# A change to a kernel

A Trainium2 kernel in Tile for eight cores. Each change is traced through the code before it is run; then its result is given, and at the end why.

## The inputs

From the reference program:

~~~python
kernel_name = 'mk_decoder_preln_d1_seqx_r2_029c3d'
~~~

The reference program's inputs, by name, type and shape, before any split over the cores:

~~~text
x: bfloat16 [4, 1024, 512]
ctx_1024: bfloat16 [4, 1024, 512]
L0_attn_Wqkv: bfloat16 [512, 1536]
L0_attn_bqkv: bfloat16 [1536]
L0_attn_Wout: bfloat16 [512, 512]
L0_attn_bout: bfloat16 [512]
L0_xattn_wq: bfloat16 [512, 512]
L0_xattn_bq: bfloat16 [512]
L0_xattn_wk: bfloat16 [512, 512]
L0_xattn_bk: bfloat16 [512]
L0_xattn_wv: bfloat16 [512, 512]
L0_xattn_bv: bfloat16 [512]
L0_xattn_wo: bfloat16 [512, 512]
L0_xattn_bo: bfloat16 [512]
L0_xattn_pos_bias: bfloat16 [1024, 1024]
L0_xattn_gamma: bfloat16 [512]
L0_xattn_beta: bfloat16 [512]
L0_xattn_w1: bfloat16 [512, 2048]
L0_xattn_b1: bfloat16 [2048]
L0_xattn_w2: bfloat16 [2048, 512]
L0_xattn_b2: bfloat16 [512]
L0_ffn_w1: bfloat16 [2048, 512]
L0_ffn_conv_w: bfloat16 [2048, 1, 3]
L0_ffn_conv_b: bfloat16 [2048]
L0_ffn_w2: bfloat16 [512, 2048]
~~~

## The kernel

This version passes the check below. Parts that the changes do not touch are left out, as marked.

~~~python
import math
import numpy as np
import concourse.tile as tile
from concourse import mybir, bass
from concourse.masks import make_identity
from concourse.libnrt import PhysicalAddress, get_dma_mask_from_physical, logical_to_physical_core_id
AF = mybir.ActivationFunctionType
ALU = mybir.AluOpType
AX = mybir.AxisListType
BF = mybir.dt.bfloat16
F16 = mybir.dt.float16
F32 = mybir.dt.float32
E = mybir.EngineType
G8 = [list(range(8))]
# ... lines 15 to 54 left out
    def tile(self, shape, dt, name, tag=None, bufs=1):
        tag = tag or name
        return self.pool.tile(list(shape), dt, name=name, tag=tag, bufs=bufs, offset=self.AT[tag])
def weave(chains, skew):
    n = max(len(c) for c in chains) + skew * (len(chains) - 1)
    for t in range(n):
        for a, c in enumerate(chains):
            i = t - skew * a
            if 0 <= i < len(c) and c[i] is not None:
                c[i]()
def kernel(tc, ins, outs):
    with tc.manual_schedule(engines={E.PE, E.Activation, E.DVE, E.Pool}):
        _body(tc, ins, outs)
def _body(tc, ins, outs):
# ... lines 69 to 71 left out
    pe, dve, act, pool, sp = nc.tensor, nc.vector, nc.scalar, nc.gpsimd, nc.sync
    alib_d = nc.inline_tensor(_alibi_table().astype(ml_dtypes.bfloat16), name="alibi_tab")
    core_d = nc.inline_tensor(_core_table(), name="core_tab")
    hf_sp = sp.partition_id() % 2
    def mm(out, lhsT, rhs, start, stop, **kw):
        pe.matmul(out, lhsT=lhsT, rhs=rhs, start=start, stop=stop, skip_group_check=True, **kw)
    def p2p(cc, out, in_, sem, arm, rank):
        lg = arm.logical
        ph = logical_to_physical_core_id(lg - lg % 8 + rank, arm.node_id_4)
        tgt = PhysicalAddress.from_phys(ph, node_id=arm.node_id_4)
        cc.remote_dma(out, in_, remote_sem=sem, pid=tgt.pnc, routing_id=tgt.rid,
                      dma_engine_mask=get_dma_mask_from_physical(int(arm) % 128, ph))
    with ExitStack() as top:
        cp = top.enter_context(tc.sbuf_pool(name="const", bufs=1))
        rp0 = top.enter_context(tc.sbuf_pool(name="rp0", bufs=1, side="right"))
        midst = ExitStack()
        mp = midst.enter_context(tc.sbuf_pool(name="mid", bufs=1, side="right"))
        st_s = ExitStack()
        stp = st_s.enter_context(tc.sbuf_pool(name="start", bufs=1, side="right"))
        pa = ExitStack()
        ap_ = pa.enter_context(tc.sbuf_pool(name="attn", bufs=1))
        psa = ExitStack()
        psA = _Banks(psa.enter_context(tc.psum_pool(name="psA", bufs=1)))
# ... lines 95 to 105 left out
        for g in range(4):
            sp.dma_start(out=x_t[:, g, :], in_=xv[:, g, :])
        wqkv = stp.tile([128, 4, 1536], BF, name="wqkv")
        wqkv_v = ins["L0_attn_Wqkv"].rearrange("(c p) n -> p c n", p=128)
        for j in (1, 0, 2):
            sp.dma_start(out=wqkv[:, :, 512 * j:512 * j + 512], in_=wqkv_v[:, :, 512 * j:512 * j + 512])
# ... lines 112 to 119 left out
        sp.dma_start(out=w1n[:], in_=ins["L0_ffn_w1"].rearrange("(a p) d -> p a d", p=128))
        w2n = mp.tile([128, 4, 256], BF, name="w2n")
        sp.dma_start(out=w2n[:], in_=ins["L0_ffn_w2"].rearrange("(a p) d -> p a d", p=128))
        al = []
        def load_al(hp):
            t = ap_.tile([128, 2, 896], BF, name="al", bufs=4)
            src = bass.AP(alib_d[:].tensor, 1024 * 2 * hp, [[1, 128], [1024, 2], [1, 896]])
            sp.dma_start(out=t[:], in_=src)
# ... lines 128 to 131 left out
        sp.dma_start(out=ctab[:].rearrange("p (o k) -> p o k", o=1), in_=core_d[:].rearrange("h p k -> p h k")[:, bass.ds(hf_sp, 1), :])
# ... lines 133 to 135 left out
        sp.dma_start(out=wout[:], in_=ins["L0_attn_Wout"].rearrange("(c p) n -> p c n", p=128))
        pw = mp.tile([128, 4, 3, 128], BF, name="pw")
        pbv = ins["L0_xattn_pos_bias"]
        sp.dma_start(out=pw[:, 0, 0, :], in_=pbv[0:128, 384:512])
        sp.dma_start(out=pw[:, 3, 2, :], in_=pbv[384:512, 512:640])
        for a in range(4):
            lo, hi = max(a - 1, 0), min(a + 1, 3)
            sp.dma_start(out=pw[:, a, lo - a + 1:hi - a + 2, :],
                         in_=pbv[128 * a:128 * a + 128, bass.ds(hf_sp * 512 + 128 * lo, 128 * (hi - lo + 1))])
        xw = {}
        for nm in ("wk", "wq", "wv"):
            xw[nm] = mp.tile([128, 4, 512], BF, name="x_" + nm)
            sp.dma_start(out=xw[nm][:], in_=ins["L0_xattn_" + nm].rearrange("(c p) n -> p c n", p=128))
        ctxt = mp.tile([128, 4, 512], BF, name="ctxt")
        sp.dma_start(out=ctxt[:], in_=ins["ctx_1024"][0].rearrange("(g p) d -> p g d", p=128))
        rows = cp.tile([1, 2, 512], BF, name="rows")
        for k, nm in enumerate(("L0_xattn_b2", "L0_xattn_bv")):
            sp.dma_start(out=rows[:, k, :], in_=ins[nm].rearrange("(o n) -> o n", o=1))
        bo_b = cp.tile([128, 2, 512], BF, name="bo_b")
        for k in range(2):
            sp.dma_start(out=bo_b[:, k, :], in_=ins[("L0_attn_bout", "L0_xattn_bo")[k]].rearrange("(o n) -> o n", o=1).broadcast_to([128, 512]))
        gb_b = cp.tile([128, 2, 512], BF, name="gb_b")
        for k, nm in enumerate(("gamma", "beta")):
            sp.dma_start(out=gb_b[:, k, :], in_=ins["L0_xattn_" + nm].rearrange("(o n) -> o n", o=1).broadcast_to([128, 512]))
# ... lines 160 to 173 left out
        def ln_small(src, tag, nb=True):
# ... lines 175 to 181 left out
            def s3():
                d["ve"] = cp.tile([128, 1], F32, name="ve", bufs=4)
                dve.tensor_scalar(d["ve"][:], d["mv"][:, 1:2], EPS, None, ALU.add)
# ... lines 185 to 195 left out
        def ln1_chain(g):
            d, ch = ln_small(lambda: x_t[:, g, :], "a", nb=False)
            def norm():
                d["xn"] = stp.tile([128, 512], BF, name="xn", bufs=2)
                dve.tensor_scalar(d["xn"][:], x_t[:, g, :], d["mv"][:, 0:1], d["rs"][:], ALU.subtract, ALU.mult)
            def tp():
# ... lines 202 to 204 left out
            def ev():
                act.copy(xnT[:, :, 128 * g:128 * g + 128], d["pt"][:])
            return ch[:3] + [None, norm, tp, ev]
        weave([ln1_chain(g) for g in range(4)], 2)
# ... lines 209 to 214 left out
        def proj(kind, j):
            d = {}
            def a(c0):
                def f():
                    if c0 == 0:
                        d["ps"] = psA.tile([128, 512], F32, name="ps", tag="mm", bufs=2)
                    for c in (c0, c0 + 1):
                        if kind == "v":
                            mm(d["ps"][:], xnT[:, c, 128 * j:128 * j + 128], wqkv[:, c, 1024:1536], c == 0, c == 3)
                        else:
                            o = 512 if kind == "k" else 0
                            mm(d["ps"][:], wqkv[:, c, o + 128 * j:o + 128 * j + 128], xnT[:, c, :], c == 0, c == 3)
                return f
            def e():
                if kind == "v":
                    dve.tensor_copy(vpo[:, j, :, 0:32], d["ps"][:].rearrange("p (h d) -> p h d", h=NH))
                else:
                    o, dst = (4, kTo) if kind == "k" else (0, qT)
                    if kind == "q" and j == 0:
                        act.activation(dst[:, j, :], d["ps"][:], AF.Identity, bias=bqk[:, o + j:o + j + 1])
                    else:
                        dve.tensor_scalar(dst[:, j, :], d["ps"][:], bqk[:, o + j:o + j + 1], None, ALU.add)
# ... lines 237 to 244 left out
        with tc.collective(replica_groups=G8, shared_outs=[wsg[:]], sems=1, stream="s0") as cc:
            inc = cc.remote_dma_broadcast_einops(wsg[:], wsum[:], remote_sem=cc.sems[0], repeat="R p f -> S p R f")
            cc.wait_inc(cc.sems[0], inc, acquire=[wsg[:]])
# ... lines 248 to 261 left out
        def xch(part):
            def f():
                js = slice(2 * part, 2 * part + 2)
                outs_ = [kTr[:, js, :]] + ([vpr[:]] if part == 0 else [])
                with tc.collective(replica_groups=G8, shared_outs=outs_, sems=2, stream="kv%d" % part) as cc:
                    for arm in tc.SwitchCoreId([E.Pool]):
                        r = arm.logical % 8
                        p2p(cc, kTr[:, js, :], kTo[:, js, :], cc.sems[0], arm, r ^ 1)
                        if part == 0:
                            p2p(cc, vpr[:], vpo[:], cc.sems[1], arm, r ^ 1)
                    cc.wait_inc(cc.sems[0], 16, acquire=[kTr[:, js, :]])
                    if part == 0:
                        cc.wait_inc(cc.sems[1], 16, acquire=[vpr[:]])
# ... lines 275 to 282 left out
        w2q = cp.tile([128, 8, 2, 512], F16, name="w2q")
        noff = cp.tile([128, 128], F16, name="noff")
        pool.memset(noff[:], -1536.0)
        corr = cp.tile([128, 512], F32, name="corr")
        def corrf(i):
            def f():
                ps = bank()
                for k in range(8):
                    mm(ps[:], noff[:], w2q[:, 4 * i + k // 2, k % 2, :], k == 0, k == 7)
                if i == 0:
                    dve.tensor_copy(corr[:], ps[:])
                else:
                    dve.tensor_tensor(corr[:], corr[:], ps[:], ALU.add)
            return f
        wst = cp.tile([128, 2], F32, name="wst")
        wd = {}
        def wq0():
            dve.tensor_reduce(wst[:], wsg[:].rearrange("p r f -> p f r"), AX.X, ALU.add)
# ... lines 301 to 305 left out
        def wq2(k, part):
            def f():
                src = (w1n, w2n)[k][:].rearrange("p a b -> p (a b)")
                if part == 0:
                    wd[k] = mp.tile([128, 1024], F16, name="qt1", bufs=1)
                    dve.tensor_scalar(wd[k][:], src, winv[:, k:k + 1], 1536.0, ALU.mult, ALU.add)
                else:
                    dve.tensor_scalar(src, wd[k][:], 1536.0, -1.0, ALU.subtract, ALU.max)
                    dve.tensor_scalar(src, src, 1.0, None, ALU.min)
# ... lines 315 to 318 left out
                def f():
                    if i == 0:
                        d["pt"] = psA.tile([128, 8, 128], BF, name="ptw", tag="mm", bufs=2)
                    for n in range(4 * i, 4 * i + 4):
                        src = w1n[:, n % 2, 128 * (n // 2):128 * (n // 2) + 128] if k == 0 else w2n[:, n % 4, 128 * (n // 4):128 * (n // 4) + 128]
                        pe.transpose(d["pt"][:, n, :], src, ident[:])
# ... lines 325 to 329 left out
        def wbc():
            with tc.collective(replica_groups=G8, shared_outs=[w1q[:], w2q[:]], sems=1, stream="s1") as cc:
                i1 = cc.remote_dma_broadcast_einops(w1q[:], w1s[:], remote_sem=cc.sems[0], repeat="R p a f -> S p a R f")
                i2 = cc.remote_dma_broadcast_einops(w2q[:], w2s[:], remote_sem=cc.sems[0], repeat="R p a f -> S p R a f")
                cc.wait_inc(cc.sems[0], i1 + i2, acquire=[w1q[:], w2q[:]])
        gk = ctab[:, 98:162].rearrange("p (a h) -> p a h", a=4)
        fq = ctab[:, 34:98].rearrange("p (a h) -> p a h", a=4)
        def vsc(g):
            pool.tensor_tensor(vps[:, g, :, :], vpr[:, g, :, :], gk[:, g, :].unsqueeze(2).broadcast_to([128, NH, 33]), ALU.mult)
# ... lines 339 to 349 left out
            def f():
                dve.tensor_reduce(wmx[:, a:a + 1], pw[:, a, :, :].rearrange("p n j -> p (n j)"), AX.X, ALU.max)
            return f
        def ew2b():
            dve.tensor_scalar(wmx[:], wmx[:], 0.0, -1.0, ALU.max, ALU.mult)
            act.activation(cc_t[:], wmx[:], AF.Exp)
        ew2 = [ew2_(0), ew2_(1), ew2_(2), ew2_(3), ew2b]
        def ew3(a):
            def f():
                act.activation(pw[:, a, :, :], pw[:, a, :, :], AF.Exp, bias=wmx[:, a:a + 1])
                if a == 0:
                    pool.tensor_scalar(pw[:, 0, 0, :], pw[:, 0, 0, :], ctab[:, 0:1], None, ALU.mult)
                if a == 3:
                    pool.tensor_scalar(pw[:, 3, 2, :], pw[:, 3, 2, :], ctab[:, 1:2], None, ALU.mult)
# ... lines 364 to 366 left out
            def f():
                d["pt"] = psA.tile([128, 3, 128], BF, name="pt3", tag="mm", bufs=2)
                for n in range(3):
                    pe.transpose(d["pt"][:, n, :], pw[:, a, n, :], ident[:])
# ... lines 371 to 375 left out
        def ew5a():
            dve.tensor_tensor(c8[:], ctab[:, 2:34].rearrange("p (a b) -> p a b", a=4), cc_t[:].unsqueeze(2).broadcast_to([128, 4, 8]), ALU.mult)
# ... lines 378 to 386 left out
            def f():
                dve.tensor_scalar(dcv[:, i // 3, i % 3, :], ident[:], convwf[:, i % 3, i // 3:i // 3 + 1], None, ALU.mult)
# ... lines 389 to 424 left out
        def aot(c):
            d = {}
            def f():
                d["pt"] = psA.tile([128, 4, 128], BF, name="pta", tag="mm", bufs=2)
                for a in range(4):
                    pe.transpose(d["pt"][:, a, :], ao[:, a, 128 * c:128 * c + 128], ident[:])
            def e():
                dve.tensor_scalar(aoT[:, c, :], d["pt"][:].rearrange("p a t -> p (a t)"), vcol[:, 8 + c:9 + c], None, ALU.add)
            return [f, e]
        def pv(i):
# ... lines 435 to 441 left out
            if g == 3:
# ... lines 443 to 445 left out
                else:
                    os_ = oss[hp]
                    tmp = ap_.tile([128, 4, 2, 33], F32, name="tmp", bufs=2)
                    dve.tensor_tensor(tmp[:], acc[:], fq[:, :, 2 * hp:2 * hp + 2].unsqueeze(3).broadcast_to([128, 4, 2, 33]), ALU.mult)
                    dve.tensor_tensor(os_[:], os_[:], tmp[:], ALU.add)
                    rc = ap_.tile([128, 4, 2], F32, name="rc", bufs=2)
                    dve.reciprocal(rc[:], os_[:, :, :, 32])
                    dve.tensor_tensor(ao[:, :, 64 * hp:64 * hp + 64].rearrange("p a (r d) -> p a r d", r=2), os_[:, :, :, 0:32],
                                      rc[:].unsqueeze(3).broadcast_to([128, 4, 2, 32]), ALU.mult)
# ... lines 455 to 464 left out
        def g_b():
            with nc.allow_low_precision("one term"):
                dve.tensor_reduce(bones[:], ident[:].rearrange("p (b j) -> p b j", b=4), AX.X, ALU.add)
        def g_sq(k, c):
            def f():
                src = (qT, kTo, kTr)[k]
                sqs[k, c] = ap_.tile([128, 512], BF, name="sqs", bufs=2)
                t = sqs[k, c]
                pool.tensor_tensor(t[:], src[:, c, :], src[:, c, :], ALU.mult)
            return f
        def g_fd(k, c):
            def f():
                t = sqs[k, c]
                dve.tensor_tensor(t[:, 0:256], t[:, 0:256], t[:, 256:512], ALU.max)
                sqf[k, c] = ap_.tile([128, 128], BF, name="sqf", bufs=4)
                dve.tensor_tensor(sqf[k, c][:], t[:, 0:128], t[:, 128:256], ALU.max)
            return f
        def g_mm(k, c):
            def f():
                ps = psA.tile([4, 128], F32, name="psg", tag="mm", bufs=2)
                mm(ps[:], bones[:], sqf[k, c][:], True, True)
                dve.tensor_reduce(gm_[:, k, c:c + 1], ps[:], AX.X, ALU.max)
            return f
        def g_v():
# ... lines 489 to 494 left out
            dve.tensor_reduce(gd["s"][:], b[:], AX.X, ALU.add)
        def g_w():
            ps = psA.tile([1, 1], F32, name="psv", tag="mm", bufs=2)
            mm(ps[:], onesf[0:4, 0:1], gd["s"][:], True, True)
            dve.tensor_scalar(vi[:], ps[:], 16.0, None, ALU.add)
        at(20, g_b)
        for a in range(4):
            at(27 + 2 * a, lambda a=a: pool.tensor_tensor(x_t[:, a, :], x_t[:, a, :], bo_b[:, 0, :], ALU.add))
# ... lines 503 to 509 left out
        def exact_attention():
# ... lines 511 to 516 left out
            with tc.For_i(0, 4, 1) as a:
                dve.tensor_copy(dist[:, 0, :], base[:])
                dve.tensor_scalar(dist[:, 1, :], base[:], sh[:], None, ALU.add)
                for sd in range(2):
                    dve.scalar_tensor_tensor(dist[:, sd, :], dist[:, sd, :], -1.0, dist[:, sd, :], ALU.mult, ALU.max)
                dve.tensor_scalar(base[:], base[:], 128.0, None, ALU.add)
                with tc.For_i(0, 4, 1) as j:
# ... lines 524 to 533 left out
                    for h in range(4):
# ... lines 535 to 540 left out
                        for sd in range(2):
                            dve.scalar_tensor_tensor(th[sd][:], dist[:, sd, :], slj[:, h:h + 1], sc[sd][:], ALU.mult, ALU.add)
# ... lines 543 to 546 left out
                        for sd in range(2):
                            act.activation(p_[:, 4 * sd:4 * sd + 4, :].rearrange("p n k -> p (n k)"), th[sd][:], AF.Exp, bias=m_[:, 2:3], scale=isq)
# ... lines 549 to 564 left out
        for i, (hp, sd, g) in enumerate(steps):
# ... lines 566 to 572 left out
            act.activation(pr[:], sc[:], AF.Exp, scale=isq)
# ... lines 574 to 583 left out
            if i == 10:
                st_s.close()
# ... lines 586 to 600 left out
        pa.close()
        late = top.enter_context(tc.sbuf_pool(name="late", bufs=1, reuse_waits="tile"))
        bk = [psA, 2]
        def bank(shape=(128, 512), dt=F32):
            return bk[0].tile(list(shape), dt, name="mmb", tag="mm", bufs=bk[1])
        wst_ = ExitStack()
        wp = wst_.enter_context(tc.sbuf_pool(name="wp", bufs=1, reuse_waits="tile"))
        af_s = ExitStack()
        bp = af_s.enter_context(tc.sbuf_pool(name="aft", bufs=1, reuse_waits="tile"))
        x1 = late.tile([128, 4, 512], F32, name="x1")
        x2 = late.tile([128, 4, 512], F32, name="x2")
        xqT = late.tile([128, 4, 512], BF, name="xqT")
        wo = wp.tile([128, 4, 512], BF, name="wo")
        sp.dma_start(out=wo[:], in_=ins["L0_xattn_wo"].rearrange("(c p) n -> p c n", p=128))
        w1 = wp.tile([128, 4, 2048], BF, name="w1")
        sp.dma_start(out=w1[:], in_=ins["L0_xattn_w1"].rearrange("(c p) n -> p c n", p=128))
        emN = wp.tile([128, 4, 512], BF, name="emN")
        embT = mp.tile([128, 4, 512], BF, name="embT")
        def op_chain(a):
            ts = slice(128 * a, 128 * a + 128)
            d = {}
            d["ps"] = ops[a]
            e, ch = ln_small(lambda: d["ps"][:], "b")
            def m0():
                for c in range(4):
                    mm(d["ps"][:], aoT[:, c, ts], wout[:, c, :], False, c == 3)
            def cpx():
                act.copy(x1[:, a, :], d["ps"][:])
            def norm():
                e["xn"] = bp.tile([128, 512], BF, name="xnb", bufs=2)
                act.activation(e["xn"][:], d["ps"][:], AF.Identity, bias=e["nb"][:], scale=e["rs"][:])
            def em():
                dve.tensor_tensor(emN[:, a, :], e["xn"][:], ctxt[:, a, :], ALU.add)
            def tp():
                e["pt"] = bank((128, 4, 128), BF)
                for c in range(4):
                    pe.transpose(e["pt"][:, c, :], emN[:, a, 128 * c:128 * c + 128], ident[:])
            def ev():
                act.copy(embT[:, :, ts], e["pt"][:])
            return [m0, lambda: (cpx(), ch[0]()), ch[1], ch[2], ch[3], norm, em, tp, ev]
        opc = [op_chain(a) for a in range(4)]
        pt3 = bank((128, 4, 128), BF)
        for a in range(4):
            pe.transpose(pt3[:, a, :], ao[:, a, 384:512], ident[:])
        act.activation(aoT[:, 3, 0:256], pt3[:, 0:2, :].rearrange("p a t -> p (a t)"), AF.Identity, bias=vcol[:, 11:12])
        dve.tensor_scalar(aoT[:, 3, 256:512], pt3[:, 2:4, :].rearrange("p a t -> p (a t)"), vcol[:, 11:12], None, ALU.add)
        weave(opc + [[None, corrf(0)]], 1)
        psa.close()
        bk[:] = [top.enter_context(tc.psum_pool(name="psB", bufs=1, reuse_waits="tile")), 8]
        kmx = cp.tile([128, 4], F32, name="kmx")
        kmr = cp.tile([128, 4], F32, name="kmr")
        kps = [bank() for m in range(4)]
        for h in range(2):
            hs_ = slice(256 * h, 256 * h + 256)
            for m in range(4):
                for c in range(4):
                    mm(kps[m][:, hs_], xw["wk"][:, c, 128 * m:128 * m + 128], embT[:, c, hs_], h == 0 and c == 0, c == 3)
                if h == 1:
                    dve.tensor_reduce(kmx[:, m:m + 1], kps[m][:], AX.X, ALU.max)
        with tc.collective(replica_groups=G8, shared_outs=[kmr[:]], sems=1, stream="s2") as cc:
            for arm in tc.SwitchCoreId([E.Pool]):
                p2p(cc, kmr[:], kmx[:], cc.sems[0], arm, (arm.logical % 8) ^ 1)
            cc.wait_inc(cc.sems[0], 16, acquire=[kmr[:]])
        sg = bp.tile([128, 4, 512], BF, name="sg")
        bqh = cp.tile([128, 4], F32, name="bqh")
        dve.tensor_scalar(bqh[:], bqx, 0.5, None, ALU.mult)
        oneh = bp.tile([128, 4, 4], BF, name="oneh")
        dve.memset(oneh[:], 0.0)
        for b in range(4):
            dve.memset(oneh[:, b, b:b + 1], 1.0)
        xe = bp.tile([128, 4, 2, 512], BF, name="xe")
        xh = bp.tile([128, 2, 2, 512], BF, name="xh")
        pool.memset(xh[:], 0.0)
        s8 = bp.tile([8, 2, 512], BF, name="s8")
        for m in range(4):
            ps = bank()
            for c in range(4):
                mm(ps[:], xw["wq"][:, c, 128 * m:128 * m + 128], embT[:, c, :], c == 0, c == 3)
            act.activation(sg[:, m, :], ps[:], AF.Tanh, bias=bqh[:, m:m + 1], scale=0.5)
            dve.tensor_scalar(sg[:, m, :], sg[:, m, :], 0.5, 0.5, ALU.mult, ALU.add)
        BO = (0, 3, 1, 2)
        pvs = {}
        for b in BO:
            ps = pvs[b] = bank()
            for c in range(4):
                mm(ps[:], embT[:, c, 128 * b:128 * b + 128], xw["wv"][:, c, :], c == 0, False)
            mm(ps[:], ones_row[:], rows[:, 1, :], False, True)
        km = cp.tile([128, 4], F32, name="km")
        dve.tensor_tensor(km[:], kmx[:], kmr[:], ALU.max)
        dve.tensor_scalar(km[:], km[:], -1.0, None, ALU.mult)
        ekT = bp.tile([128, 4, 512], BF, name="ekT")
        for m in range(4):
            act.activation(ekT[:, m, :], kps[m][:], AF.Exp, bias=km[:, m:m + 1])
        spb = None
        pte = {}
        for b in BO:
            pte[b] = bank((128, 4, 128), BF)
            for m in range(4):
                pe.transpose(pte[b][:, m, :], ekT[:, m, 128 * b:128 * b + 128], ident[:])
            src = pte[b][:].rearrange("p m t -> p (m t)")
            act.copy(xe[:, b, 1, :], src)
            dve.tensor_tensor(xe[:, b, 0, :], xe[:, b, 1, :], pvs[b][:], ALU.mult)
        with tc.collective(replica_groups=G8, shared_outs=[xh[:]], sems=1, stream="s3") as cc:
            for arm in tc.SwitchCoreId([E.Pool]):
                r = arm.logical % 8
                if r % 2 == 0:
                    p2p(cc, xh[:, 0, :, :], xe[:, 3, :, :], cc.sems[0], arm, r ^ 1)
                else:
                    p2p(cc, xh[:, 1, :, :], xe[:, 0, :, :], cc.sems[0], arm, r ^ 1)
            cc.wait_inc(cc.sems[0], 16, acquire=[xh[:]])
        spb = [bank((4, 512)) for _ in range(2)]
        for i, b in enumerate(BO):
            for k in range(2):
                mm(spb[k][:], oneh[:, b, :], xe[:, b, k, :], i == 0, i == 3)
        act.copy(s8[0:4, 0, :], spb[0][:])
        act.copy(s8[0:4, 1, :], spb[1][:])
        with tc.collective(replica_groups=G8, shared_outs=[s8[4:8, :, :]], sems=1, stream="s3b") as cc:
            for arm in tc.SwitchCoreId([E.Pool]):
                r = arm.logical % 8
                p2p(cc, s8[4:8, :, :], s8[0:4, :, :], cc.sems[0], arm, r ^ 1)
            cc.wait_inc(cc.sems[0], 16, acquire=[s8[4:8, :, :]])
        for a in range(4):
            pool.tensor_tensor(emN[:, a, :], emN[:, a, :], bo_b[:, 1, :], ALU.add)
        for a in range(4):
            pool.tensor_tensor(x1[:, a, :], x1[:, a, :], gb_b[:, 1, :], ALU.add)
        nd = {}
        for k in (1, 0):
            for m in range(4):
                ps = nd[m, k] = bank()
                ms = slice(128 * m, 128 * m + 128)
                for b in range(4):
# ... lines 732 to 738 stand in the diff
                ms = slice(128 * m, 128 * m + 128)
                mm(ps[:, 0:128], xh[:, 0, k, ms], ewT[:, 0, 2, :], False, False)
                mm(ps[:, 384:512], xh[:, 1, k, ms], ewT[:, 5, 0, :], False, False)
                mm(ps[:], s8[:, k, ms], cf8[:], False, True)
# ... lines 743 to 754 stand in the diff
                pe.transpose(pt[:, c, 128 * (a % 2):128 * (a % 2) + 128], src[:, 128 * c:128 * c + 128], ident[:])
        hp_ = {}
        def wo_chain(a):
            ts = slice(128 * a, 128 * a + 128)
            d = {}
            e, ch = ln_small(lambda: d["ps"][:], "c")
            def m0():
                ps = d["ps"] = bank()
                for c in range(4):
                    mm(ps[:], yT[:, c, ts], wo[:, c, :], c == 0, False)
                mm(ps[:], ident[:], emN[:, a, :], False, True)
            def norm():
                e["zn"] = wp.tile([128, 512], BF, name="zn", bufs=4)
                act.activation(e["zn"][:], d["ps"][:], AF.Identity, bias=e["nb"][:], scale=e["rs"][:])
            def tp():
                if a % 2 == 0:
                    hp_[a // 2] = bank((128, 4, 256), BF)
                half_t(e["zn"], hp_[a // 2], a)
            def ev():
                if a % 2 == 1:
                    pt = hp_[a // 2]
                    for c in range(4):
                        dst = aT[:, c, 256 * (a // 2):256 * (a // 2) + 256]
                        if c % 2 == 0:
# ... lines 779 to 786 stand in the diff
        fp1 = ff_s.enter_context(tc.sbuf_pool(name="ff1", bufs=1, reuse_waits="tile"))
        w2 = fp1.tile([128, 16, 512], BF, name="w2")
        sp.dma_start(out=w2[:], in_=ins["L0_xattn_w2"].rearrange("(c p) n -> p c n", p=128))
        h1T = fp1.tile([128, 16, 512], BF, name="h1T")
# ... lines 791 to 796 stand in the diff
                    for c in range(4):
                        mm(ps[:, 256 * k:256 * k + 256], w1[:, c, 128 * m:128 * m + 128], aT[:, c, hs_], k == 0 and c == 0, c == 3)
                m = 2 * m2
                for k in range(3):
                    dcvf(24 * h + 3 * m2 + k)()
                act.activation(h1T[:, m, hs_], ps[:, 0:256], AF.Relu, bias=b1_c[:, m:m + 1])
                dve.tensor_scalar(h1T[:, m + 1, hs_], ps[:, 256:512], b1_c[:, m + 1:m + 2], 0.0, ALU.add, ALU.max)
        hpq = {}
        s1536 = cp.tile([128, 1], F32, name="s1536")
        dve.memset(s1536[:], 1536.0)
        def sm1(nm, n=1):
            return cp.tile([128, n], F32, name=nm, bufs=4)
        def f1_chain(a):
            ts = slice(128 * a, 128 * a + 128)
            d = {}
            e, ch = ln_small(lambda: d["ps"][:], "d")
            e2, ch2 = ln_small(lambda: x2[:, a, :], "e", nb=False)
            def m0():
                ps = d["ps"] = bank()
                for c in range(16):
                    mm(ps[:], h1T[:, c, ts], w2[:, c, :], c == 0, False)
                mm(ps[:], ones_row[:], rows[:, 0, :], False, False)
                for c in range(4):
                    mm(ps[:, 128 * c:128 * c + 128], aT[:, c, ts], ident[:], False, c == 3)
            def norm():
                d["t1"] = fp1.tile([128, 512], BF, name="t1d", bufs=2)
                act.activation(d["t1"][:], d["ps"][:], AF.Identity, bias=e["nb"][:], scale=e["rs"][:])
            def gm():
                d["t2"] = fp1.tile([128, 512], BF, name="t2d", bufs=2)
                dve.tensor_tensor(d["t2"][:], d["t1"][:], gb_b[:, 0, :], ALU.mult)
            def ad():
                dve.tensor_tensor(x2[:, a, :], d["t2"][:], x1[:, a, :], ALU.add)
            def mx1():
                d["mx"] = sm1("mx", 2)
                dve.tensor_reduce(d["mx"][:, 0:1], x2[:, a, :], AX.X, ALU.max)
            def mx2():
                dve.tensor_reduce(d["mx"][:, 1:2], x2[:, a, :], AX.X, ALU.min)
            def dd():
                t = d["dd"] = sm1("dd", 2)
                dve.tensor_scalar(t[:], d["mx"][:], e2["mv"][:, 0:1], None, ALU.subtract)
                d["nm"] = sm1("smn")
                dve.tensor_scalar(d["nm"][:], e2["mv"][:, 0:1], -1.0, None, ALU.mult)
            def amx():
                t = d["dd"]
                d["am"] = sm1("am")
                dve.scalar_tensor_tensor(d["am"][:], t[:, 1:2], -1.0, t[:, 0:1], ALU.mult, ALU.max)
            def sc1_():
                d["t"] = sm1("ivt")
                dve.tensor_scalar(d["t"][:], d["am"][:], e2["rs"][:], 1e-5, ALU.mult, ALU.max)
            def sc2_():
                d["r"] = sm1("ivr")
                dve.reciprocal(d["r"][:], d["t"][:])
                d["iv"] = sm1("iv")
                dve.tensor_scalar(d["iv"][:], d["t"][:], 1.0 / 127.0, None, ALU.mult)
            def sc3_():
                d["s"] = sm1("sq")
                dve.scalar_tensor_tensor(d["s"][:], d["r"][:], 127.0, e2["rs"][:], ALU.mult, ALU.mult)
            def sc4_():
                d["b"] = sm1("sb")
                dve.tensor_scalar(d["b"][:], d["nm"][:], d["s"][:], 1536.0, ALU.mult, ALU.add)
            def q1():
                d["q16"] = fp1.tile([128, 512], F16, name="q16", bufs=3)
                act.activation(d["q16"][:], x2[:, a, :], AF.Identity, bias=d["b"][:], scale=d["s"][:])
            def q2():
                d["xq"] = fp1.tile([128, 512], BF, name="xq", bufs=4)
                dve.tensor_scalar(d["xq"][:], d["q16"][:], 1536.0, d["iv"][:], ALU.subtract, ALU.mult)
            def tp():
                if a % 2 == 0:
                    hpq[a // 2] = bank((128, 4, 256), BF)
                half_t(d["xq"], hpq[a // 2], a)
            def ev():
                if a % 2 == 1:
                    act.copy(xqT[:, :, 256 * (a // 2):256 * (a // 2) + 256], hpq[a // 2][:])
# ... lines 870 to 876 stand in the diff
        fq_s = ExitStack()
        fp0 = fq_s.enter_context(tc.sbuf_pool(name="ffnh", bufs=1, reuse_waits="tile", side="right"))
        hs = fp0.tile([128, 16, 514], BF, name="hs")
        def hmm(h, m0, m1):
            hs_ = slice(256 * h, 256 * h + 256)
            for m2 in range(m0, m1):
                ps = bank()
                for k in range(2):
                    m = 2 * m2 + k
                    for c in range(4):
                        mm(ps[:, 256 * k:256 * k + 256], w1q_l(c, m), xqT[:, c, hs_], k == 0 and c == 0, c == 3)
                dst = hs[:, 2 * m2:2 * m2 + 2, 1 + 256 * h:257 + 256 * h]
                src = ps[:].rearrange("p (k t) -> p k t", k=2)
                if m2 % 2:
# ... lines 891 to 900 stand in the diff
        dve.tensor_copy(edge[:, 0, :], xqT[:, :, 0])
        dve.tensor_copy(edge[:, 1, :], xqT[:, :, 511])
        with tc.collective(replica_groups=G8, shared_outs=[halr[:]], sems=1, stream="s4") as cc:
            for arm in tc.SwitchCoreId([E.Pool]):
                r = arm.logical % 8
                if r % 2 == 0:
                    p2p(cc, halr[:, 0, :], edge[:, 1, :], cc.sems[0], arm, r ^ 1)
# ... lines 908 to 921 stand in the diff
            for m in range(16):
                for c in range(4):
# ... lines 924 to 929 stand in the diff
            st = []
            def mmf(m2):
                def f():
                    ps = bank((128, 2, 256))
                    for k in range(2):
                        m = 2 * m2 + k
                        for t in range(3):
                            mm(ps[:, k, :], dcv[:, m, t, :], hs[:, m, 256 * h + t:256 * h + t + 256], k == 0 and t == 0, t == 2)
                    for k in range(2):
                        m = 2 * m2 + k
                        act.activation(slT[:, m, hs_], ps[:, k, :], AF.Silu, bias=convb_c[:, m:m + 1])
                return f
            def red(i):
                def f():
                    mx = fp.tile([128, 256], BF, name="mx", bufs=3)
                    dve.tensor_reduce(mx[:], slT[:, 4 * i:4 * i + 4, hs_].rearrange("p m t -> p t m"), AX.X, ALU.max, apply_absolute_value=True)
                    if i:
                        mn = fp.tile([128, 256], BF, name="mn", bufs=2)
                        dve.tensor_tensor(mn[:], d["mx"][:], mx[:], ALU.max)
                        mx = mn
                    d["mx"] = mx
                return f
            for m2 in range(8):
                st.append(mmf(m2))
                if m2 % 2:
                    st.append(red(m2 // 2))
            return st
        def scale1(h):
            d = D[h]
            pt = bank((128, 2, 128), BF)
            for n in range(2):
                pe.transpose(pt[:, n, :], d["mx"][:, 128 * n:128 * n + 128], ident[:])
            am = sm1("amf", 2)
            dve.tensor_reduce(am[:], pt[:], AX.X, ALU.max)
            iv = sm1("ivf", 2)
            dve.tensor_scalar(iv[:], am[:], 1e-5, 1.0 / 127.0, ALU.max, ALU.mult)
            sc1 = sm1("scf", 2)
            dve.reciprocal(sc1[:], iv[:])
            dg = d["dg"] = fp.tile([128, 2, 128], F32, name="dg", bufs=2)
            for n in range(2):
                dve.tensor_scalar(dg[:, n, :], ident32[:], sc1[:, n:n + 1], None, ALU.mult)
            osc = d["osc"] = sm1("osc", 2)
            dve.tensor_scalar(osc[:], iv[:], wmean[:, 1:2], None, ALU.mult)
        def scale2(h):
# ... lines 974 to 1066 stand in the diff
~~~

## The check

Each version is built for the chip and then run in the instruction-level simulator with its race detector on. The run must end, and the outputs must be finite and agree with the reference within bounds. A version can fail by a data race, a semaphore race, a deadlock, NaN or inf, wrong values, a read of memory that it has not written, or a refusal by the build. The simulator fills memory that was never written with NaN and refuses most reads of bytes that still belong to an earlier tile. Tile gives a tile its slot at its first write; tiles of one tag take their slots in the order in which the code first writes them, while other ready work may be reordered; a deadlock over slots is found when the kernel is built.

## Change 1, to the kernel above

~~~diff
--- before.py
+++ after.py
@@ -732,7 +732,9 @@
                     lo, hi = max(0, b - 1), min(3, b + 1)
                     mm(ps[:, 128 * lo:128 * hi + 128], xe[:, b, k, ms], ewT[:, b + 1, lo - b + 1:hi - b + 2, :].rearrange("p n t -> p (n t)"), b == 0, False)
         yT = bp.tile([128, 4, 512], BF, name="yT")
-        rds, tns = {}, {}
+        rds, tns, rdb = {}, {}, {}
+        def yTf(m):
+            dve.tensor_tensor(yT[:, m, :], tns[m][:], rdb[m][:], ALU.mult)
         for k in (1, 0):
             for m in range(4):
                 ps = nd[m, k]
@@ -743,12 +745,17 @@
                 if k == 1:
                     rds[m] = bp.tile([128, 512], F32, name="rd%d" % m)
                     act.activation(rds[m][:], ps[:], AF.Ln)
+                    if m == 3:
+                        for n in range(4):
+                            rdb[n] = bp.tile([128, 512], BF, name="rdb%d" % n)
+                            act.activation(rdb[n][:], rds[n][:], AF.Exp, scale=-1.0)
                 else:
                     tns[m] = bp.tile([128, 512], BF, name="tn%d" % m)
                     dve.tensor_tensor(tns[m][:], ps[:], sg[:, m, :], ALU.mult)
-        for m in range(4):
-            act.activation(rds[m][:], rds[m][:], AF.Exp, scale=-1.0)
-            dve.tensor_tensor(yT[:, m, :], tns[m][:], rds[m][:], ALU.mult)
+                    if m > 1:
+                        yTf(m - 2)
+        yTf(2)
+        yTf(3)
         aT = wp.tile([128, 4, 512], BF, name="aT")
         def half_t(src, pt, a):
             for c in range(4):
@@ -779,8 +786,13 @@
                             dve.tensor_scalar(dst, pt[:, c, :], gam_c[:, c:c + 1], bet_c[:, c:c + 1], ALU.mult, ALU.add)
                         else:
                             act.activation(dst, pt[:, c, :], AF.Identity, bias=bet_c[:, c:c + 1], scale=gam_c[:, c:c + 1])
-            return [m0, ch[0], ch[1], ch[2], ch[3], norm] + [None] * 10 + [tp, ev]
-        weave([wo_chain(a) for a in range(4)] + [[corrf(1)]], 4)
+            return [m0, ch[0], ch[1], ch[2], ch[3], norm], [tp, ev]
+        woc = [wo_chain(a) for a in range(4)]
+        corrf(1)()
+        weave([c[0] for c in woc], 4)
+        for a in (0, 1):
+            for f in woc[a][1]:
+                f()
         af_s.close()
         midst.close()
         ff_s = ExitStack()
@@ -791,6 +803,9 @@
         for h in range(2):
             hs_ = slice(256 * h, 256 * h + 256)
             for m2 in range(8):
+                if h == 0 and m2 in (4, 5):
+                    for f in woc[m2 - 2][1]:
+                        f()
                 ps = bank()
                 for k in range(2):
                     m = 2 * m2 + k
@@ -870,7 +885,7 @@
             c1 = [m0, ch[0], ch[1], ch[2], ch[3], norm, gm, ad, ch2[0], mx1, lambda: (ch2[1](), ch2[2]()), mx2, dd, amx, sc1_, sc2_, sc3_, sc4_, q1, q2]
             return c1, [tp, ev]
         chs = [f1_chain(a) for a in range(4)]
-        SK = 10
+        SK = 14
         weave([chs[a][0] + ([None] * (3 * SK + 2 - a * SK - len(chs[a][0])) + chs[a][1] if a < 2 else []) for a in range(4)], SK)
         def w1q_l(c, m):
             return w1q[:, c, m // 2, 128 * (m % 2):128 * (m % 2) + 128]
@@ -891,10 +906,11 @@
                     dve.tensor_scalar(dst, src, wmean[:, 0:1], None, ALU.mult)
                 else:
                     act.activation(dst, src, AF.Copy, scale=wmean[:, 0:1])
-        hmm(0, 0, 8)
+        hmm(0, 0, 6)
         for a in (2, 3):
             for f in chs[a][1]:
                 f()
+        hmm(0, 6, 8)
         halr = fp0.tile([128, 2, 4], BF, name="halr")
         dve.memset(halr[:], 0.0)
         edge = fp0.tile([128, 2, 4], BF, name="edge")
@@ -908,14 +924,7 @@
                 else:
                     p2p(cc, halr[:, 1, :], edge[:, 0, :], cc.sems[0], arm, r ^ 1)
             cc.wait_inc(cc.sems[0], 16, acquire=[halr[:]])
-        hmm(1, 0, 8)
-        ff_s.close()
-        wst_.close()
-        fp = top.enter_context(tc.sbuf_pool(name="ffn", bufs=1, reuse_waits="tile"))
         hal = fp0.tile([128, 4, 2], BF, name="hal")
-        outf = outs[0].rearrange("b s d -> (b s) d").rearrange("(r a p) d -> p r a d", r=8, p=128)
-        slT = fp.tile([128, 16, 512], BF, name="slT")
-        D = {}
         def halo():
             dve.tensor_copy(hal[:], halr[:].rearrange("p s c -> p c s"))
             psh = bank((128, 16, 2))
@@ -924,6 +933,15 @@
                     mm(psh[:, m, :], w1q_l(c, m), hal[:, c, :], m == 0 and c == 0, c == 3)
             dve.tensor_scalar(hs[:, :, 0], psh[:, :, 0], wmean[:, 0:1], None, ALU.mult)
             dve.tensor_scalar(hs[:, :, 513], psh[:, :, 1], wmean[:, 0:1], None, ALU.mult)
+        hmm(1, 0, 5)
+        halo()
+        hmm(1, 5, 8)
+        ff_s.close()
+        wst_.close()
+        fp = top.enter_context(tc.sbuf_pool(name="ffn", bufs=1, reuse_waits="tile"))
+        outf = outs[0].rearrange("b s d -> (b s) d").rearrange("(r a p) d -> p r a d", r=8, p=128)
+        slT = fp.tile([128, 16, 512], BF, name="slT")
+        D = {}
         def conv(h):
             d = D[h] = {}
             hs_ = slice(256 * h, 256 * h + 256)
@@ -974,93 +992,94 @@
             d = D[h]
             pb_ = bank((128, 256))
             mm(pb_[:], onesf[:], d["dg"][:].rearrange("p n t -> p (n t)"), True, True)
-            sB = d["sB"] = fp.tile([128, 256], F32, name="sB", bufs=2)
-            act.copy(sB[:], pb_[:])
+            d["sB"] = pb_
             d["q"] = fp.tile([128, 16, 256], F16, name="qT", bufs=2)
-        def quant(h, m2):
+        def qmul(h, m2):
             d = D[h]
-            t = fp.tile([128, 2, 256], F32, name="qt", bufs=3)
-            dve.tensor_tensor(t[:], slT[:, 2 * m2:2 * m2 + 2, 256 * h:256 * h + 256], d["sB"][:].unsqueeze(1).broadcast_to([128, 2, 256]), ALU.mult)
-            act.activation(d["q"][:, 2 * m2:2 * m2 + 2, :], t[:], AF.Identity, bias=s1536[:])
-        def qpool(h, m2):
+            t = d["t", m2] = fp.tile([128, 2, 256], F32, name="qp" if m2 > 4 else "qt", bufs=3 if m2 > 4 else 5)
+            (pool if m2 > 4 else dve).tensor_tensor(t[:], slT[:, 2 * m2:2 * m2 + 2, 256 * h:256 * h + 256], d["sB"][:].unsqueeze(1).broadcast_to([128, 2, 256]), ALU.mult)
+        def qadd(h, m2):
             d = D[h]
-            t = d["tp", m2] = fp.tile([128, 2, 256], F32, name="qp", bufs=3)
-            pool.tensor_tensor(t[:], slT[:, 2 * m2:2 * m2 + 2, 256 * h:256 * h + 256], d["sB"][:].unsqueeze(1).broadcast_to([128, 2, 256]), ALU.mult)
-        def qpool2(h, m2):
-            d = D[h]
-            act.activation(d["q"][:, 2 * m2:2 * m2 + 2, :], d["tp", m2][:], AF.Identity, bias=s1536[:])
-        def out_mm(h, n, m0=0, m1=16):
+            act.activation(d["q"][:, 2 * m2:2 * m2 + 2, :], d["t", m2][:], AF.Identity, bias=s1536[:])
+        def zz(h, n):
+            a = 2 * h + n
+            dve.scalar_tensor_tensor(x2[:, a, :], corr[:], D[h]["osc"][:, n:n + 1], x2[:, a, :], ALU.mult, ALU.add)
+        def out_mm(h, n, m0=0, m1=16, cs=slice(0, 512)):
             d = D[h]
             if m0 == 0:
-                d["o", n] = bank()
+                d["o", n, cs.start] = bank((128, cs.stop - cs.start))
             for m in range(m0, m1):
-                mm(d["o", n][:], d["q"][:, m, 128 * n:128 * n + 128], w2q[:, m // 2, m % 2, :], m == 0, m == 15)
-        def out_(h, n):
+                mm(d["o", n, cs.start][:], d["q"][:, m, 128 * n:128 * n + 128], w2q[:, m // 2, m % 2, cs], m == 0, m == 15)
+        def out_(h, n, cs=slice(0, 512)):
             d = D[h]
             a = 2 * h + n
-            o1 = fp.tile([128, 512], F32, name="o1", bufs=2)
-            dve.tensor_tensor(o1[:], d["o", n][:], corr[:], ALU.add)
-            ot = fp.tile([128, 512], BF, name="ot", bufs=4)
-            dve.scalar_tensor_tensor(ot[:], o1[:], d["osc"][:, n:n + 1], x2[:, a, :], ALU.mult, ALU.add)
+            sem = cc_o.sems[a + (cs.start > 0)]
+            ot = fp.tile([128, cs.stop - cs.start], BF, name="ot%d" % (cs.stop - cs.start), bufs=3)
+            dve.scalar_tensor_tensor(ot[:], d["o", n, cs.start][:], d["osc"][:, n:n + 1], x2[:, a, cs], ALU.mult, ALU.add)
             for arm in tc.SwitchCoreId([E.Pool, E.SP]):
                 r = arm.logical % 8
                 if r == 0:
                     lg = arm.logical
                     me = int(arm) % 128
                     n_in = sum(bin(get_dma_mask_from_physical(logical_to_physical_core_id(lg + q, arm.node_id_4), me)).count("1") for q in range(1, 8))
-                    sp.dma_start(out=outf[:, 0, a, :], in_=ot[:])
+                    sp.dma_start(out=outf[:, 0, a, cs], in_=ot[:])
                     if a == 0:
                         cc_o.wait_entry_barrier(synchronizes=[])
-                    cc_o.wait_inc(cc_o.sems[a], n_in, acquire=[og[:, a, :, :]])
-                    sp.dma_start(out=outf[:, 1:8, a, :], in_=og[:, a, 1:8, :])
+                    cc_o.wait_inc(sem, n_in, acquire=[og[:, a, :, cs]])
+                    sp.dma_start(out=outf[:, 1:8, a, cs], in_=og[:, a, 1:8, cs])
                 else:
-                    p2p(cc_o, og[:, a, r, :], ot[:], cc_o.sems[a], arm, 0)
-        halo()
+                    p2p(cc_o, og[:, a, r, cs], ot[:], sem, arm, 0)
         for f in conv(0):
             f()
         og = fp.tile([128, 4, 8, 512], BF, name="og")
-        with tc.collective(replica_groups=G8, shared_outs=[og[:]], sems=4, stream="o") as cc_o:
+        with tc.collective(replica_groups=G8, shared_outs=[og[:]], sems=5, stream="o") as cc_o:
             c1 = conv(1)
             c1[0]()
             c1[1]()
+            c1[3]()
             scale1(0)
+            c1[4]()
             c1[2]()
-            c1[3]()
-            c1[4]()
+            c1[6]()
             scale2(0)
+            for m2 in (5, 0, 6, 1, 7, 2):
+                qmul(0, m2)
+            c1[7]()
+            c1[9]()
+            c1[5]()
+            qmul(0, 3)
+            qmul(0, 4)
+            c1[10]()
+            c1[8]()
+            c1[11]()
+            for m2 in range(8):
+                qadd(0, m2)
+            out_mm(0, 0)
+            scale1(1)
+            out_mm(0, 1, 0, 8)
+            scale2(1)
+            qmul(1, 5)
+            qmul(1, 0)
+            qadd(1, 0)
+            qmul(1, 6)
+            qmul(1, 1)
+            qadd(1, 1)
+            zz(0, 0)
+            out_(0, 0)
+            qmul(1, 7)
+            for m2 in (2, 3, 4):
+                qmul(1, m2)
+                qadd(1, m2)
             for m2 in (5, 6, 7):
-                qpool(0, m2)
-            c1[5]()
-            dve_q = [lambda m2=m2: quant(0, m2) for m2 in range(5)]
-            c1[6]()
-            c1[7]()
-            c1[8]()
-            dve_q[0]()
-            c1[9]()
-            c1[10]()
-            dve_q[1]()
-            dve_q[2]()
-            c1[11]()
-            out_mm(0, 0, 0, 6)
-            scale1(1)
-            dve_q[3]()
-            dve_q[4]()
-            for m2 in (5, 6, 7):
-                qpool2(0, m2)
-            out_mm(0, 0, 6, 16)
-            scale2(1)
-            for m2 in (5, 6, 7):
-                qpool(1, m2)
-            out_mm(0, 1)
-            for m2 in range(4):
-                quant(1, m2)
-            out_(0, 0)
-            quant(1, 4)
-            for m2 in (5, 6, 7):
-                qpool2(1, m2)
+                qadd(1, m2)
+            out_mm(0, 1, 8, 16)
+            zz(0, 1)
             out_(0, 1)
+            zz(1, 0)
+            zz(1, 1)
             out_mm(1, 0)
             out_(1, 0)
-            out_mm(1, 1)
-            out_(1, 1)
+            for c in range(2):
+                out_mm(1, 1, 0, 16, slice(256 * c, 256 * c + 256))
+                out_(1, 1, slice(256 * c, 256 * c + 256))
         fq_s.close()
~~~

### Trace

1. Hunks in the diff's order.
   - Normaliser: new BF tiles `rdb0` to `rdb3` in `bp`. The Exp moves into the `k == 1` pass at `m == 3`, and `yTf(m)` multiplies `tns[m]` by `rdb[m]`.
   - `wo_chain` now returns two lists. `corrf(1)` runs alone, and the transposes for a = 0, 1 follow the weave.
   - In the first FFN loop, the transposes of a = 2, 3 run at `h == 0`, `m2` 4 and 5.
   - `SK` goes from 10 to 14.
   - `hmm(0, 0, 8)` is split at 6.
   - The call `halo()` moves up, between `hmm(1, 0, 5)` and `hmm(1, 5, 8)`, and `hal` now stands before both. The opening of `fp` stays after them.
   - `scale2` drops the SBUF tile `sB` and binds `d["sB"] = pb_`. `quant`, `qpool` and `qpool2` become `qmul` and `qadd`, with tags `qt` (5 buffers) and `qp` (3). `zz` folds `corr` into `x2`. `out_mm` and `out_` take a column slice, and there are 5 semaphores.
   - The tail schedule is rewritten.

2. Normaliser. At k = 1, m = 0..3 each write `rds[m]` with Ln. At m = 3 the loop over n reads `rds[0]` to `rds[3]`, all written by then, and writes `rdb[n]`. At k = 0, m = 2 calls `yTf(0)` and m = 3 calls `yTf(1)`, and `yTf(2)` and `yTf(3)` follow. `tns[m - 2]` exists at each call. Is `yT` allocated before use? Yes: `yT = bp.tile(...)` stands above. The growth in `bp` is 4 × 1 KiB; the total cannot be formed from the printed lines.

3. Banks here. `nd` takes 8 banks, 4 per k. `corrf(1)` then asks for a bank freed by the `rds` Ln reads of k = 1. Its matmuls read `w2q[:, 4 + k // 2, k % 2, :]` for k = 0..7, indices 4..7, inside 8. It adds into `corr`, which `corrf(0)` wrote in the earlier weave.

4. The wo chains. The weave runs m0 to `norm` for a = 0..3, and `zn` has `bufs=4`, so four tiles live together fit. After it, a = 0 takes `hp_[0]`, a = 1 fills the other half and `ev` writes `aT[:, c, 0:256]`. For h = 0 the FFN reads only `aT[:, c, 0:256]`, which is written. At m2 = 4 and 5, a = 2 and 3 fill `hp_[1]` and write `aT[:, c, 256:512]`, before h = 1 reads it. Does `af_s.close()` remove something the late part needs? `half_t` reads `zn` from `wp` and `aT` is in `wp`; `ident` is already used by the `pw` transposes long before, and `wst_` closes much later. This closes.

5. `SK = 14`. The padding for a = 0 is 3·14 + 2 − 0 − 20 = 24 and for a = 1 is 44 − 14 − 20 = 10, both non-negative. The transposes of a = 0 land at step 44, and a = 1's at 14 + 30 = 44. Within step 44 chain 0 is called before chain 1, so `hpq[0]` exists when a = 1 uses it. a = 1's `ev` at step 45 reads both halves.

6. `hmm` split. `hmm(0, ...)` reads `xqT[:, c, 0:256]`, filled from a = 0, 1. The transposes for a = 2, 3 run before `edge` reads column 511. `xq` has 4 buffers for 4 chains.

7. Halo. `hal` is written from `halr` after `cc.wait_inc(cc.sems[0], 16, acquire=[halr[:]])`. It writes `hs[:, :, 0]` and `hs[:, :, 513]`, while `hmm(1, ...)` writes columns 257..512, so they are disjoint. `psh` is 16 × 2 fp32, one bank. `conv(0)` comes after all of them.

8. Conv order. `conv(1)` returns 12 steps: 0, 1 matmul, 2 reduce, 3, 4, 5 reduce, 6, 7, 8 reduce, 9, 10, 11 reduce. The calls are 0, 1, 3, 4, 2, 6, 7, 9, 5, 10, 8, 11. Reduce 5 needs slices 4..7 from steps 3 and 4, reduce 8 needs 6 and 7, reduce 11 needs 9 and 10; each is issued earlier. Reduces run 2, 5, 8, 11, so the `if i:` chain stays valid.

9. The scale broadcast. `pb_ = bank((128, 256))` calls `bk[0].tile(...)`, and `bk[0]` is `top.enter_context(tc.psum_pool(name="psB", ...))`. So `pb_` is a PSUM tile. Formerly `act.copy(sB[:], pb_[:])` placed it in SBUF. That line is removed, and `d["sB"] = pb_` names the PSUM tile itself.

10. Who reads `d["sB"]`? `qmul` does: `(pool if m2 > 4 else dve).tensor_tensor(t[:], slT[...], d["sB"][:].unsqueeze(1).broadcast_to([128, 2, 256]), ALU.mult)`. For m2 = 0..4 VectorE reads one input from SBUF (`slT`) and one from PSUM. The Trainium skill's PSUM page allows VectorE at most one tensor input in PSUM, so this half is legal. For m2 = 5, 6, 7 the engine is `pool`.

11. Is the pool branch reached, and is `sB` rebound first? The tail calls `scale2(0)` and then `for m2 in (5, 0, 6, 1, 7, 2): qmul(0, m2)`. The first trip is m2 = 5 > 4, so `nc.gpsimd.tensor_tensor` takes `pb_` as its second input. No line between them copies `pb_` to SBUF or rebinds `d["sB"]`. The same follows for m2 = 6, 7 and for `qmul(1, 5)`, `qmul(1, 6)`, `qmul(1, 7)`: six instructions. The skill's PSUM page says GpSimd can never touch PSUM and that a GpSimd op with a PSUM operand fails the back end's verifier. The engine is written out as `pool`, not left for selection, so the operand is illegal on every schedule.

12. Remaining places: slots. `qmul(0, 0..4)` holds five `qt` and `qmul(0, 5..7)` three `qp`, which match `bufs`. The `qadd(0, m2)` calls precede the h = 1 tiles. `sB` of h = 0 holds one bank across `c1[7]`, `c1[9]`, `c1[10]`; eight banks suffice.

13. Output. `zz` gives x2 + corr·osc, then `out_` gives o·osc plus that, which equals (o + corr)·osc + x2. Each `zz(h, n)` precedes its `out_`. The semaphore index `a + (cs.start > 0)` is 0, 1, 2, 3 and then 4, within `sems=5`. The last two slices of a = 3 use separate semaphores and separate columns of `og`. `ot512` is used three times and `ot256` twice, with 3 buffers each.

14. Weighing. Data flow, halo timing, bank counts and semaphores close. The Pool read of the PSUM tile in step 11 is an operand the hardware does not allow, reached unconditionally while the kernel is built and met before any simulated run. The forecast is a refusal by the build.

Verdict before the run: the build refuses it (chance of passing: 2 in 100).

### Result

The version was refused by the build.

~~~text
ValueError: I-6881 (InstTensorTensor): ins[1], tensor 'mmb_6877', is in PSUM, which the Pool engine (nc.gpsimd) cannot read or write, and the compiler refuses it. Issue this instruction on nc.vector or nc.scalar, or give it a tensor in SBUF
~~~

## Trying a fix

Step 11 found this fault: ins[1], `mmb_6877`, is the bank `pb_` bound by `d["sB"] = pb_`, and I-6881 is a Pool multiply of `qmul`. Pool needs an SBUF copy of the scale, while VectorE may keep reading the bank, as the change intends.

~~~diff
--- before.py
+++ after.py
@@ -994,9 +994,11 @@
             mm(pb_[:], onesf[:], d["dg"][:].rearrange("p n t -> p (n t)"), True, True)
             d["sB"] = pb_
+            sP = d["sP"] = fp.tile([128, 256], F32, name="sP", bufs=1)
+            act.copy(sP[:], pb_[:])
             d["q"] = fp.tile([128, 16, 256], F16, name="qT", bufs=2)
         def qmul(h, m2):
             d = D[h]
             t = d["t", m2] = fp.tile([128, 2, 256], F32, name="qp" if m2 > 4 else "qt", bufs=3 if m2 > 4 else 5)
-            (pool if m2 > 4 else dve).tensor_tensor(t[:], slT[:, 2 * m2:2 * m2 + 2, 256 * h:256 * h + 256], d["sB"][:].unsqueeze(1).broadcast_to([128, 2, 256]), ALU.mult)
+            (pool if m2 > 4 else dve).tensor_tensor(t[:], slT[:, 2 * m2:2 * m2 + 2, 256 * h:256 * h + 256], d["sP" if m2 > 4 else "sB"][:].unsqueeze(1).broadcast_to([128, 2, 256]), ALU.mult)
         def qadd(h, m2):
             d = D[h]
~~~

All six Pool multiplies now read SBUF. The second `sP` waits for `qmul(0, 7)`, which is issued before `scale2(1)`, so one buffer cannot deadlock. The changed tags `qt`, `qp`, `ot512`, `ot256` and `sP` take 21.5 KiB, against 22 KiB before the change. A fault hidden behind the refusal remains possible, in the 4 KiB of `rdb` or in `gam_c` and `bet_c`, now read after `midst.close()`. Chance of passing: 80 in 100.

The patched version was refused by the build.

~~~text
ValueError: Not enough space for pool "aft" with 44.03125 kb per partition, max_allocated=0 in MemoryType.SB. There was 40.90625 kb per partition left
Pool allocated at kernel.py:609
~~~

### A second try, on top of the first

The Pool operand no longer appears; a fault that it hid now shows. Pool `aft` is `bp`. Per partition its printed tiles take: `xnb` 2 KiB, `sg` 4, `oneh` 0.03125, `xe` 8, `xh` 4, `s8` 2, `ekT` 4, `yT` 4, `rd0` to `rd3` 8, `tn0` to `tn3` 4, and the new `rdb0` to `rdb3` 4. The sum is the 44.03125 of the message, against 40.90625 left, 3.125 too much. The change's line `rdb[n] = bp.tile(...)` set it off: without it the sum is 40.03125. Trace step 2 counted the 4 KiB but left the total open. A repair has to hold the bfloat16 reciprocals in existing space. `yT` has their shape and dtype, and each slice is otherwise first written by `yTf(m)`, so Exp can write there and the product replace it in place.

~~~diff
--- before.py
+++ after.py
@@ -733,7 +733,7 @@
                     mm(ps[:, 128 * lo:128 * hi + 128], xe[:, b, k, ms], ewT[:, b + 1, lo - b + 1:hi - b + 2, :].rearrange("p n t -> p (n t)"), b == 0, False)
         yT = bp.tile([128, 4, 512], BF, name="yT")
-        rds, tns, rdb = {}, {}, {}
+        rds, tns = {}, {}
         def yTf(m):
-            dve.tensor_tensor(yT[:, m, :], tns[m][:], rdb[m][:], ALU.mult)
+            dve.tensor_tensor(yT[:, m, :], tns[m][:], yT[:, m, :], ALU.mult)
         for k in (1, 0):
             for m in range(4):
@@ -748,6 +748,5 @@
                     if m == 3:
                         for n in range(4):
-                            rdb[n] = bp.tile([128, 512], BF, name="rdb%d" % n)
-                            act.activation(rdb[n][:], rds[n][:], AF.Exp, scale=-1.0)
+                            act.activation(yT[:, n, :], rds[n][:], AF.Exp, scale=-1.0)
                 else:
                     tns[m] = bp.tile([128, 512], BF, name="tn%d" % m)
~~~

`aft` returns to 40.03125 KiB, below the 40.90625 left. Each slice of `yT` is written by Exp, then read and replaced by one VectorE product with identical access patterns, before `wo_chain` reads it; Tile orders these through the tile. The values equal those of `rdb`. Pool `ffn` stays 0.5 KiB below its former size in the changed tags. What remains is a fault that the build has not reached yet, such as a wait cycle in the reordered tail. Chance of passing: 84 in 100.

The patched version passed the check.

The run confirms both mends: the Pool multiplies of `qmul` read an SBUF copy, and `aft` fits with the reciprocals in `yT`. The patch cures both faults for the check, though the patched version was not run on a chip. It brings the dropped copy back for Pool, which now waits for `sP`, and gives up the separate `rdb` tiles; VectorE still reads the bank directly. The second try says that a repair has to hold the bfloat16 reciprocals in existing space; that is too strict, for Exp could also write back into `rds[m]`, as before the change. No hunk was tested alone.

## Why change 1 failed

The rule that decides the first refusal is in the message and in the Trainium skill's PSUM page: GpSimd can neither read nor write PSUM. Before the change `qpool` also ran on Pool, but `act.copy(sB[:], pb_[:])` had put its operand into SBUF.

The second refusal follows a different rule. A pool must fit into the space per partition that is left when it is placed, and tiles with different names, no common tag and no `offset=` each take their own slot. Before the change Exp wrote back into `rds[m]`, so the reciprocals needed no further tile.

On a chip. The build refuses this version, so no program exists and nothing reaches a chip.

The trace in hindsight. The forecast of a refusal was right, and step 11 decided it, on step 9's finding that the SBUF copy was gone. The trace missed a second refusal behind it. Step 2 says that the total in `bp` cannot be formed from the printed lines; that is false, for every tile of `bp` is printed. What the printed code does not give is the space left for the pool, so the overflow itself showed only in the build's message.

One detail of step 12 does not follow from code order: the last reader of h = 0's `sB`, `qmul(0, 4)`, stands before `c1[10]()`, so of the matmul steps code order shows the bank held across `c1[7]` and `c1[9]` only. The matmuls of `c1[10]` run on another engine and may still overlap that read. The forecast does not rest on it.

The patched version keeps the moved halo, the `conv` order, `SK = 14` and the five-semaphore output, so its pass supports steps 5 to 8 and 13.

To carry over. When a change drops a PSUM-to-SBUF copy and hands the PSUM tile to its readers, list every reader with the engine each loop index selects. One Pool reader among Vector readers is enough for the build to refuse the kernel. When a change adds tiles, compare the sum of the whole pool with the space left for it; where it does not fit, a tile that is free at that point may hold the new values.
